# A change to a kernel

A Trainium2 kernel in raw Bass. Each change is traced through the code before it is run; then its result is given, and at the end why.

## The inputs

From the reference program:

~~~python
kernel_name = 'mk_adj_ffn_d1_adj_r2_1af256'
~~~

The reference program's inputs, by name, type and shape:

~~~text
x: float32 [8192, 128]
adj: float32 [8192, 8192]
L0_gnn_gcn_w: float32 [128, 128]
L0_gnn_gcn_b: float32 [128]
L0_gnn_ln_g: float32 [128]
L0_gnn_ln_b: float32 [128]
L0_gnn_w_in: float32 [128, 512]
L0_gnn_conv_w: float32 [256, 4]
L0_gnn_conv_b: float32 [256]
L0_gnn_w_xp: float32 [256, 40]
L0_gnn_w_dt: float32 [8, 256]
L0_gnn_b_dt: float32 [256]
L0_gnn_A_log: float32 [256, 16]
L0_gnn_D_skip: float32 [256]
L0_gnn_w_out: float32 [256, 128]
L0_ffn_W1: float32 [128, 512]
L0_ffn_b1: float32 [512]
L0_ffn_Wg: float32 [512, 8]
L0_ffn_bg: float32 [8]
L0_ffn_Wd: float32 [8, 512, 128]
L0_ffn_bd: float32 [8, 128]
~~~

## The kernel

This version passes the check below. Parts that the changes do not touch are left out, as marked.

~~~python
from contextlib import ExitStack
import concourse.bass as bass
from concourse import mybir
P = 128
T = 512
SLOTS = 16
GROUP = 2
RING = 4
BC_RING = 4
EPS = 1e-5
TAPS = 4
EXPERTS = 8
PICKS = 4
# ... lines 14 to 31 stand in the diff
F32R = mybir.dt.float32r
# ... lines 33 to 37 left out
COLS = {}
# ... lines 39 to 44 left out
def gnn_mamba_moe(nc, x_rows, x_cols, adj, vecs, consts, sel, gcn_w, w_in, w_xp, w_dt, w_out, W1, Wg, Wd, bd, out):
    J = x_rows.shape[1]
    N = x_cols.shape[1]
    TILES = N // T
    GROUPS = J // GROUP
    BLOCKS = T // P
    BATCHES = TILES - 4
    SPACE = EXPERTS * 2048
    assert TILES % 2 == 0 and TILES >= 6 and GROUPS % RING == 0 and GROUP * GROUPS == J
    with ExitStack() as ctx:
        def sb(name, shape, dt=F32):
            return ctx.enter_context(nc.sbuf_tensor(name, shape, dt))
        def bank(name, n=1):
# ... lines 58 to 60 left out
        ident, center, mean = const_sb[:, 0, :], const_sb[:, 1, :], const_sb[:, 2, :]
        gcn_sb = sb("gcn_sb", [P, P])
        win_sb = sb("win_sb", [P, 4, P])
        w1_sb = sb("w1_sb", [P, 4, P])
        wxp_sb = sb("wxp_sb", [P, 2, P])
        wdt_sb = sb("wdt_sb", [40, 2, P])
# ... lines 67 to 70 left out
        eps_col = sb("eps_col", [P, 1])
        fold, bg_col = sb("fold", [P, EXPERTS]), sb("bg_col", [P, 1])
        nodes = sb("nodes", [P, J, P])
        ring = sb("ring", [P, RING, GROUP, T])
        front_a = sb("front_a", [P, T])
        front_b = sb("front_b", [P, T])
        conv_in = sb("conv_in", [P, 2, TAPS - 1 + T])
        z_sb = sb("z_sb", [P, 2, 2, T])
        u_sb = sb("u_sb", [P, 2, T])
        soft = sb("soft", [P, 2, T])
        dt_sb = sb("dt_sb", [P, 2, 2, T])
        dtu_sb = sb("dtu_sb", [P, 2, T])
        low_sb = sb("low_sb", [40, T])
        rows_sb = sb("rows_sb", [2 * SLOTS, T])
        bc_ring = sb("bc_ring", [P, BC_RING, 2, T])
        bc_dram = nc.dram_tensor("bc_dram", (2, SLOTS, 2, T), F32)
        decay = sb("decay", [P, 2, 2, T])
        hidden = sb("hidden", [P, 2, 2, T])
        h_c = sb("h_c", [P, 2, 2, T])
        state = sb("state", [P, 2, SLOTS])
        y_sum = sb("y_sum", [P, 2, T])
        y_gated = soft
        x_tile = sb("x_tile", [P, BLOCKS, P])
        xn_cols = soft[:, 0]
        H = sb("H", [P, 4, T])
# ... lines 96 to 151 left out
        ps_adj = bank("ps_adj")
        inject = bank("inject", 2)
        ps_f = bank("ps_f", 2)
        ps_y = bank("ps_y")
        ps_e = bank("ps_e", 2)
        x_flat = x_rows.rearrange("p j c -> (p j) c")
        def vec(name, j=0, n=1):
            first = COLS[name][0] + j
            return vec_sb[:, first:first + n]
        def scratch(e, n):
            return (hidden, h_c)[e].rearrange("p a b n -> p (a b n)")[:, 0:n * P].rearrange("p (j d) -> p j d", d=P)
        def h_bank(k):
            return (ps_e[:, 0], ps_e[:, 1], ps_y[:, 0], ps_f[:, 1])[k]
        def lane_of(f):
            return ((front_a, H3, ps_f), (bt_sb, H2, ps_e))[f % 2]
        def rows_of(f):
            return (got[:, 0], got[:, 1], got_late[:, 0], got_late[:, 1], got[:, 0])[f]
        def experts_of(f):
# ... lines 170 to 177 stand in the diff
            return ap.unsqueeze(2).broadcast_to([P, EXPERTS, PICKS])
        def over_turns(ap):
            return ap.rearrange("p e m -> p (e m)").unsqueeze(1).broadcast_to([P, PICKS, EXPERTS * PICKS])
# ... lines 181 to 185 left out
        def sem(name, per=1):
# ... lines 187 to 191 left out
        ring_in = [sem(f"ring_in{r}") for r in range(RING)]
        adj_used = sem("adj_used", GROUPS)
# ... lines 194 to 197 left out
        node_sum, node_cen, node_sq, node_var, node_ready = (
            sem("node_sum"), sem("node_cen"), sem("node_sq"), sem("node_var"), sem("node_ready"))
        node_ln, node_rstd = sem("node_ln"), sem("node_rstd")
        agg_ready, gcn_done, gcn_ready = sem("agg_ready"), sem("gcn_done"), sem("gcn_ready")
        cen_done, sq_ready, var_done = sem("cen_done"), sem("sq_ready"), sem("var_done")
        ln_ready, rstd_ready, hn_ready = sem("ln_ready"), sem("rstd_ready"), sem("hn_ready")
        xz_done, xz_ready, tail_ready = sem("xz_done", 4), sem("xz_ready", 4), sem("tail_ready")
        conv_first, conv_step = sem("conv_first", 2), sem("conv_step", 2 * (TAPS - 1))
        u_ready, dbc_done = sem("u_ready"), sem("dbc_done")
        rows_ready, low_ready, rows_out = sem("rows_ready"), sem("low_ready"), sem("rows_out", 16)
        bc_in = [sem(f"bc_in{k}", 16 * SLOTS // BC_RING) for k in range(BC_RING)]
        dt_done, abs_ready, relu_ready, exp_ready, soft_ready, dt_ready, dtu_ready = (
            sem("dt_done", 2), sem("abs_ready", 2), sem("relu_ready", 2), sem("exp_ready", 2), sem("soft_ready", 2),
            sem("dt_ready"), sem("dtu_ready"))
        decay_ready, inject_ready, scan_ready = (
            sem("decay_ready", SLOTS), sem("inject_ready", SLOTS), sem("scan_ready", SLOTS))
        hc_ready, state_ready, y_step = sem("hc_ready", SLOTS), sem("state_ready", SLOTS), sem("y_step", SLOTS)
# ... lines 215 to 219 left out
        h_done, h_ready, logit_done = sem("h_done", 4), sem("h_ready", 4), sem("logit_done")
# ... lines 221 to 231 left out
        class Count:
            def __init__(self, eng, i):
                self.eng, self.i = eng, i
            def value(self, s, d, n):
                v = (self.i + d) * PER[s.name] + n
                return v if v > 0 else None
            def landed(self, pair, d, r):
                self.wait(pair[r], d, 16 * PICKS - 8 * PICKS * r)
            def wait(self, s, d, n):
                v = self.value(s, d, n)
                if v is not None:
# ... lines 243 to 262 stand in the diff
                return ((0, s + 1),) if mamba else ()
# ... lines 264 to 266 left out
        def _(sp):
            def small_weights():
                sp.wait_ge(pad_ready, 1)
# ... lines 270 to 295 left out
            def body(i, p, adjacency, front, mamba, ffn, scatter, batch, late):
                c = Count(sp, i)
                q = 1 - p
                if i == TILES - 2:
                    sp.wait_ge(adj_used, GROUPS * TILES)
                    sp.dma_start(wd_dense, Wd).then_inc(dense_in, 16)
# ... lines 302 to 312 stand in the diff
                        fill_first_blocks()
                    if i == 3 and s % 2 == 0:
                        expert_row(s // 2)
                    if s == 0 and i == 4:
                        sp.wait_ge(table_in, 16 * 2 * EXPERTS)
                        sp.wait_ge(part_step, 6)
                        sp.dma_start(wd_rows.ap()[:, 0:3, 4 * P:],
                                     bd_parts[:].bitcast(F32)).then_inc(part_in, 16)
                    if s == 9 and batch:
                        sp.wait_ge(zero_in, 16)
# ... lines 323 to 330 left out
                    if s == 13 and i == TILES - 1:
                        fill_behind_tails()
                        c.wait(scat_in, -1, 16 * BLOCKS)
                        sp.wait_ge(swept, 16 * EXPERTS)
# ... lines 335 to 337 left out
                        late_experts(0, -2)
# ... lines 339 to 345 stand in the diff
                            dma.wait_op(x1_ready, used, "sem-ge")
                        dma.then_inc(x_in, 16)
            def late_rows(f):
                sp.wait_ge(flush_step, 15 * f + 15)
                load_rows(rows_of(f), 2 + f, row_late[f])
            def late_experts(f, d):
                if d is not None:
                    Count(sp, BATCHES + f).wait(by_done, d, PICKS)
# ... lines 354 to 366 left out
        def _(pool):
# ... lines 368 to 381 left out
            def scatter_out(r, j):
                nc.gpsimd.indirect_dma_start(
# ... lines 384 to 390 stand in the diff
                for s in range(SLOTS):
                    if late and s in out_slots:
                        c.wait(o_ready, -5, PICKS + 1)
                    if scatter and s == 1:
# ... lines 395 to 399 left out
                    if fast and s in (6, 7):
                        c.wait(dest_step, -1, 5)
                        c.wait(xn_ready, -1, BLOCKS)
                        c.wait(id_step, -1, 1)
# ... lines 404 to 415 stand in the diff
                    if scatter and s in ((1, 2) if fast else (1, 2, 3, 4)):
# ... lines 417 to 431 left out
        def _(act):
# ... lines 433 to 437 left out
            for e in range(9):
# ... lines 439 to 444 left out
                if e:
                    act.wait_ge(node_var, e)
                    rstd = row_rstd[:, (e - 1) * part:e * part]
                    nc.scalar.activation(rstd, rstd, ACT.Ln, bias=eps_col[:, 0:1], scale=1.0 / P).then_inc(node_ln, 1)
                    act.wait_ge(node_ln, e)
                    nc.scalar.activation(rstd, rstd, ACT.Exp, scale=-0.5).then_inc(node_rstd, 1)
# ... lines 451 to 454 left out
            nc.scalar.copy(xz_bias[:], ps_y[:, 0, 0:4]).then_inc(start_a, 1)
            act.wait_ge(start_a, 2)
            act.wait_ge(start_v, 12)
# ... lines 458 to 515 stand in the diff
                                             ).then_inc(ln2_ready, 1)
                        c.wait(ln2_ready, -1, 1)
                        nc.scalar.activation(rstd2[:], rstd2[:], ACT.Exp, scale=-0.5).then_inc(rstd2_ready, 1)
                    if ffn and s == (2 if fast else 5):
                        c.wait(stat_step, -1, 2 * BLOCKS + 1)
                        for b in range(BLOCKS):
                            nc.scalar.activation(xn_rows[:, q, b], x1_rows[:, q, b], ACT.Identity,
                                                 bias=shift[:, b:b + 1], scale=rstd2[:, b:b + 1]).then_inc(xn_ready, 1)
                    if ffn and s == (3 if fast else 6):
# ... lines 525 to 559 stand in the diff
                            nc.scalar.activation(H[:, k], h_bank(k), ACT.Gelu, bias=vec("b1", k)
                                                 ).then_inc(h_ready, 1)
# ... lines 562 to 574 stand in the diff
                        c.wait(bt_done, -4, 1)
                        c.wait(bh_done, -5, 4)
                        nc.scalar.copy(bt_sb[:], ps_e[:, 0]).then_inc(bt_ready, 1)
                    if front and s == f[11]:
                        c.wait(wout_done, 0, 0)
# ... lines 580 to 597 stand in the diff
                    if batch and s in ((6, 7) if fast else (11, 13)):
# ... lines 599 to 666 left out
        def _(dve):
# ... lines 668 to 789 left out
            def residual(c, q):
# ... lines 791 to 793 left out
                nc.vector.tensor_tensor(x1_rows[:, q], ps_y[:, 0].rearrange("p (b c) -> p b c", b=BLOCKS),
                                        x_tile[:], ALU.add).then_inc(x1_ready, 1)
# ... lines 796 to 802 left out
            def norm_shift(c):
                c.wait(rstd2_ready, -1, 1)
# ... lines 805 to 816 stand in the diff
                c.wait(gate_step, -1, 0)
                sums_of = ps_y[:, 0, 0:BLOCKS * EXPERTS].rearrange("p (b e) -> p b e", b=BLOCKS)
# ... lines 819 to 822 left out
            def probability(c, q):
                c.wait(gate_step, -1, 2)
                nc.vector.scalar_tensor_tensor(out=pick[:], in0=logit[:], scalar=0.0,
                                               in1=over_blocks(vec("desc", 0, EXPERTS)), op0=ALU.is_ge,
                                               op1=ALU.mult).then_inc(gate_step, 1)
# ... lines 828 to 835 left out
# ... lines 836 to 854 stand in the diff
# ... lines 855 to 859 left out
                    if batch and s == 1:
                        c.wait(dest_step, -2, 5)
                        c.wait(ctrl_step, -5, 10)
                        c.landed(row_in, -6, p)
                        c.landed(wd_in, -6, p)
                        control(c, -4, p, False)
                    if ffn and not fast and s == 3:
                        residual(c, q)
# ... lines 868 to 904 stand in the diff
                        logits_below_max(c)
                    if ffn and not fast and s == 14:
# ... lines 907 to 922 left out
                    if batch and s == (9 if fast else 15):
# ... lines 924 to 939 stand in the diff
                b, half = u // 2, u % 2
                dve.wait_ge(unit_done, u + 1)
                for n in range(4):
                    e = 4 * half + n
# ... lines 944 to 978 left out
        def _(pe):
            def product(dst, pairs):
                for n, (stationary, moving) in enumerate(pairs):
                    last = nc.tensor.matmul(dst, stationary, moving, start=(n == 0), stop=(n == len(pairs) - 1))
                return last
# ... lines 984 to 1015 left out
            def logit_parts():
                for k in range(4):
                    last = product(ps_y[P // 4 * k:P // 4 * (k + 1), 0], [(wg_sb[:, k], H[:, k])])
                last.then_inc(part_logits, 1)
            def logits():
                for b in range(BLOCKS):
                    last = product(ps_y[:, 0, b * EXPERTS:(b + 1) * EXPERTS],
                                   [(front_b[:, b * P:(b + 1) * P], fold[:])])
                last.then_inc(logit_done, 1)
            def logit_parts_of(c):
# ... lines 1026 to 1032 stand in the diff
                for s in range(SLOTS):
                    if ffn and s == 1 and i <= 4:
                        c.wait(y_ready, -1, 1)
# ... lines 1036 to 1065 stand in the diff
                        residual_product()
                    if ffn and s == (3 if fast else 5):
# ... lines 1068 to 1099 stand in the diff
                            logit_parts_of(c)
                        c.wait(cols_ready, -1, 1)
                        logits()
                    if batch and s == (5 if fast else 9):
                        c.landed(row_in, -4, p)
                        c.wait(h_ready, -1, 4)
# ... lines 1106 to 1201 left out
def kernel(**inputs):
# ... lines 1203 to 1207 left out
    x, adj = a["x"], a["adj"]
    N, D = x.shape
    J = N // P
# ... lines 1211 to 1220 left out
        first, n = COLS[name]
        vecs[:, first:first + n] = v
    eye = np.eye(P, dtype=np.float32)
    mean = np.full((P, P), 1.0 / P, np.float32)
# ... lines 1225 to 1230 left out
    for first in (0, 32, 64):
# ... lines 1232 to 1254 left out
~~~

## The check

Each version is built for the chip and then run in the instruction-level simulator with its race detector on. The run must end, and the outputs must be finite and agree with the reference within bounds. A version can fail by a data race, a semaphore race, a deadlock, NaN or inf, wrong values, a read of memory that it has not written, or a refusal by the build. The simulator fills memory that was never written with NaN and refuses most reads of bytes that still belong to an earlier tile. The race detector takes semaphore waits and drains, with what follows from them, as order. Queue order serves between TensorE's matmuls and transposes, except in the row-tile case below; on another engine it does not order a compute instruction's write after an earlier compute instruction's read, whatever the distance. It also counts as data races, when nothing orders them, two engines on one PSUM bank and 32-partition quadrant, reads included; two matmuls from different row tiles of one tiling mode into one bank and quadrant; and two Pool instructions in which different Q7 cores both read or both write the same 16 partitions, the cores being counted from each operand's start partition. A wait on an engine's compute instruction covers its earlier compute instructions. Most reads of SBUF or PSUM bytes last written under another tensor's name are refused, padding included.

## Change 1, to the kernel above

~~~diff
--- before.py
+++ after.py
@@ -14,18 +14,23 @@
 FLUSH = 5
 REC = 2 * P + 2
 OUT_SLOTS = (0, 10, 11, 12)
-EVEN = (2,) * SLOTS
 SHARE = (3, 3, 2, 3, 2, 2, 2, 1, 2, 2, 0, 3, 2, 3, 0, 2)
-MAIN = {-2: EVEN, -1: (0, 1, 1, 0, 0, 1, 0, 0, 5, 1, 0, 1, 1, 1, 1, 0),
-        0: (0, 0, 0, 0, 0, 0, 0, 3, 2, 2, 3, 2, 2, 3, 3, 3),
-        1: (0, 0, 0, 2, 2, 2, 2, 2, 2, 2, 2, 2, 2, 2, 2, 2),
-        2: (0, 0, 2, 2, 2, 2, 2, 2, 2, 2, 2, 2, 2, 2, 2, 2),
-        3: (0, 3, 2, 2, 2, 2, 2, 2, 2, 2, 2, 2, 2, 2, 2, 3)}
-LEAD = {0: (4, 3, 3, 3, 3, 3), 1: (4, 3, 2), 2: (3, 3), 3: (4,)}
-FRONT = {0: (7, 7, 7, 7, 8, 8, 9, 10, 11, 12, 12, 13, 14, 15, 15, 15),
-         1: (2, 2, 3, 3, 4, 5, 6, 7, 8, 9, 10, 11, 12, 13, 14, 15),
-         2: (2, 2, 3, 3, 4, 5, 6, 7, 8, 9, 10, 11, 12, 13, 14, 15),
-         3: (1, 1, 2, 3, 4, 5, 6, 7, 8, 9, 10, 11, 12, 13, 14, 15)}
+PLAN = {-3: ((0, 0, (1,) * SLOTS),),
+        -2: ((0, 16, (0, 1, 1, 0, 0, 1, 0, 0, 5, 1, 0, 1, 1, 1, 1, 1)),),
+        -1: ((0, 30, (2,)), (1, 0, (0, 1, 1, 1, 1, 1, 1, 1, 2, 1, 2, 1, 2, 2, 2, 2))),
+        0: ((1, 21, (3, 3, 3, 2)), (2, 0, (0, 0, 0, 0, 0, 0, 0, 0, 0, 1, 1, 1, 1, 2, 2, 2))),
+        1: ((2, 10, (4, 4, 4, 3, 4, 3)), (3, 0, (0, 0, 0, 0, 0, 0, 0, 2, 1, 2, 2, 2, 2, 2, 2, 2))),
+        2: ((3, 17, (4, 4, 4, 3)), (4, 0, (0, 0, 0, 0, 2, 2, 2, 2, 2, 2, 2, 2, 2, 2, 2, 2))),
+        3: ((4, 24, (4, 4)), (5, 0, (0, 0, 2, 2, 2, 2, 2, 2, 2, 2, 2, 2, 2, 2, 2, 2))),
+        4: ((5, 28, (4,)), (6, 0, (0, 3, 2, 3, 2, 2, 2, 1, 2, 2, 0, 3, 2, 3, 0, 2))),
+        5: ((6, 29, (3,)), (7, 0, (0, 3, 2, 3, 2, 2, 2, 1, 2, 2, 1, 3, 2, 3, 0, 2))),
+        6: ((7, 30, (2,)), (8, 0, (1, 3, 2, 3, 2, 2, 2, 1, 2, 2, 1, 3, 2, 3, 1, 2)))}
+FRONT = {-1: (1, 1, 2, 3, 4, 4, 5, 6, 8, 9, 10, 11, 12, 13, 14, 15),
+         0: (4, 4, 5, 6, 7, 7, 8, 9, 11, 12, 12, 13, 14, 15, 15, 15),
+         1: (7, 7, 8, 8, 9, 9, 10, 11, 12, 13, 13, 14, 14, 15, 15, 15),
+         2: (5, 5, 6, 6, 7, 7, 8, 9, 10, 11, 11, 12, 13, 14, 15, 15),
+         3: (3, 3, 4, 4, 5, 5, 6, 7, 8, 9, 10, 11, 12, 13, 14, 15),
+         4: (1, 1, 2, 3, 4, 5, 6, 7, 8, 9, 10, 11, 12, 13, 14, 15)}
 ALU = mybir.AluOpType
 ACT = mybir.ActivationFunctionType
 F32 = mybir.dt.float32
@@ -170,8 +175,12 @@
             return (wd_ring[:, 0], wd_ring[:, 1], wd_late, wd_ring[:, 0], wd_ring[:, 1])[f]
         def dense_bank(n):
             return (ps_adj[:, 0], inject[:, 0], inject[:, 1], ps_y[:, 0])[n]
-        def over_halves(ap):
-            return ap.unsqueeze(1).broadcast_to([P, 2, T])
+        def over_halves(ap, w):
+            return ap[:, 0:w].unsqueeze(1).broadcast_to([P, 2, w])
+        def width(m):
+            return T // 2 if m < 2 else T
+        def columns_of(m):
+            return slice(T // 2, T) if m == 1 else slice(0, width(m))
         def over_experts(ap):
             return ap.unsqueeze(2).broadcast_to([P, BLOCKS, EXPERTS])
         def over_picks(ap):
@@ -243,20 +252,18 @@
                     self.eng.wait_ge(s, v)
         def stages(i):
             live = lambda k: 0 <= k < TILES
-            return dict(adjacency=live(i + 2), front=live(i + 1), mamba=live(i), ffn=live(i - 1), scatter=live(i - 2),
+            step = lambda m: 0 <= m <= TILES
+            return dict(adjacency=step(i + 3), front=step(i + 2), mamba=step(i + 1), ffn=live(i - 1), scatter=live(i - 2),
                         batch=0 <= i - 4 < BATCHES, late=0 <= i - 5 < BATCHES)
         def bodies(eng, body):
-            for i in range(-2, TILES):
+            for i in range(-3, TILES):
                 body(i, i % 2, **stages(i))
         def groups_at(i, s):
-            found, tile = [], i + 1
-            for table in (LEAD, MAIN):
-                counts = table.get(i, () if table is LEAD else SHARE)
-                if 0 <= tile < TILES and counts:
-                    first = GROUPS - sum(counts) if table is LEAD else 0
+            found = []
+            for tile, first, counts in PLAN.get(i, ((i + 2, 0, SHARE),)):
+                if tile < TILES:
                     at = first + sum(counts[:s])
                     found += [(tile, g) for g in range(at, at + (counts[s] if s < len(counts) else 0))]
-                tile += 1
             return found
         def next_state(s, mamba, front):
             if s + 1 < SLOTS:
@@ -302,11 +309,19 @@
                     sp.dma_start(bd_cells, bd[0:BLOCKS * EXPERTS].rearrange("p b c -> p (b c)")).then_inc(dense_in, 16)
                 for s in range(SLOTS):
                     for tile, g in groups_at(i, s):
-                        dma = sp.dma_start(ring[:, g % RING], adj[tile, g])
-                        used = tile * GROUPS + g - RING + 1
-                        if used > 0:
-                            dma.wait_op(adj_used, used, "sem-ge")
-                        dma.then_inc(ring_in[g % RING], 16)
+                        if tile == 0:
+                            half, pair = g // (GROUPS // 2), 2 * (g % (GROUPS // 2))
+                            part = ring[:, g % RING].rearrange("p a (b n) -> p (a b) n", b=2)
+                            for n in range(2):
+                                dma = sp.dma_start(part[:, GROUP * n:GROUP * (n + 1)],
+                                                   adj[0, pair + n, :, :, half * T // 2:(half + 1) * T // 2])
+                                if g >= RING:
+                                    dma.wait_op(adj_used, g - RING + 1, "sem-ge")
+                                dma.then_inc(ring_in[g % RING], 16)
+                        else:
+                            dma = sp.dma_start(ring[:, g % RING], adj[tile, g])
+                            dma.wait_op(adj_used, tile * GROUPS + g - RING + 1, "sem-ge")
+                            dma.then_inc(ring_in[g % RING], 16)
                         if (tile, g) == (0, RING - 1):
                             small_weights()
                     if i == 1 and s == 0:
@@ -339,7 +354,7 @@
                         late_experts(1, -2)
                         late_rows(2)
                         late_experts(2, None)
-                    if s == (8 if ffn and not front else SLOTS - 1) and mamba:
+                    if s == (8 if ffn and not front else SLOTS - 1) and i >= 0:
                         used = c.value(x1_ready, 0, 0)
                         dma = sp.dma_start(x_tile[:], x_flat[i * T:(i + 1) * T, :].rearrange("(b p) c -> p b c", p=P))
                         if used is not None:
@@ -384,7 +399,7 @@
                     out=out, out_offset=bass.IndirectOffsetOnAxis(ap=out_at[:, r, j:j + 1], axis=0),
                     in_=o_sb[:, r, j], in_offset=None, bounds_check=N - 1, oob_is_err=False).then_inc(out_in[r], 16)
             def body(i, p, adjacency, front, mamba, ffn, scatter, batch, late):
-                c = Count(pool, i)
+                c, st, w = Count(pool, i), Count(pool, i + 1), width(i + 1)
                 q = 1 - p
                 fast = ffn and not front
                 out_slots = (0, 3, 4, 5) if fast else OUT_SLOTS
@@ -404,12 +419,12 @@
                         for b in (2 * s - 12, 2 * s - 11):
                             scatter_rows(q, b)
                     if mamba:
-                        c.wait(scan_ready, 0, s + 1)
+                        st.wait(scan_ready, 0, s + 1)
                         for d, t in next_state(s, mamba, front):
-                            c.wait(inject_ready, d, t + 1)
-                        c.wait(y_step, 0, s - 1)
-                        nc.gpsimd.tensor_tensor(h_c[:, s % 2], hidden[:, s % 2],
-                                                over_halves(bc_ring[:, s % BC_RING, 1]), ALU.mult
+                            st.wait(inject_ready, d, t + 1)
+                        st.wait(y_step, 0, s - 1)
+                        nc.gpsimd.tensor_tensor(h_c[:, s % 2, :, 0:w], hidden[:, s % 2, :, 0:w],
+                                                over_halves(bc_ring[:, s % BC_RING, 1], w), ALU.mult
                                                 ).then_inc(hc_ready, 1)
                     if late and s in out_slots:
                         scatter_out(q, out_slots.index(s))
@@ -458,58 +473,63 @@
             def logit_columns(c, front):
                 c.wait(part_logits, -1, 1)
                 if front:
-                    c.wait(hn_ready, 1, 1)
+                    c.wait(hn_ready, 2, 1)
                 nc.scalar.activation(front_b[:], ps_y[:, 0], ACT.Identity, bias=bg_col[:, 0:1]).then_inc(cols_ready, 1)
             def body(i, p, adjacency, front, mamba, ffn, scatter, batch, late):
-                c = Count(act, i)
+                c, st = Count(act, i), Count(act, i + 1)
                 q = 1 - p
                 fast = ffn and not front
+                last, w = width(i + 1), width(i + 2)
+                z_of = z_sb[:, max(i + 1, 0) % 2, :, columns_of(i + 2)]
                 f = FRONT.get(i, range(SLOTS))
                 def keep_state(s):
-                    for d, t, live in ((0, s - 1, mamba), (-1, SLOTS - 1, ffn)):
+                    for d, t, live in ((0, s - 1, mamba), (-1, SLOTS - 1, mamba and i >= 0)):
                         if live and (t >= 0 if d == 0 else s == 0):
-                            c.wait(scan_ready, d, t + 1)
-                            nc.scalar.copy(state[:, :, t:t + 1], hidden[:, t % 2, :, T - 1:T]).then_inc(state_ready, 1)
+                            end = width(i + 1 + d)
+                            st.wait(scan_ready, d, t + 1)
+                            nc.scalar.copy(state[:, :, t:t + 1], hidden[:, t % 2, :, end - 1:end]).then_inc(state_ready, 1)
                 def exp_decay(s):
                     for d, t in next_state(s, mamba, front):
-                        c.wait(dt_ready, d, 1)
-                        c.wait(scan_ready, d, t - 1)
+                        n = width(i + 1 + d)
+                        st.wait(dt_ready, d, 1)
+                        st.wait(scan_ready, d, t - 1)
                         for h in range(2):
-                            exp = nc.scalar.activation(decay[:, t % 2, h], dt_sb[:, p if d == 0 else q, h], ACT.Exp,
+                            exp = nc.scalar.activation(decay[:, t % 2, h, 0:n], dt_sb[:, q if d == 0 else p, h, 0:n], ACT.Exp,
                                                        scale=negA[:, h, t:t + 1])
                         exp.then_inc(decay_ready, 1)
                 def fetch_rows(s):
-                    for d, t in ((0, s + 2), (1, s + 2 - SLOTS)):
-                        if (mamba if d == 0 else front) and 0 <= t < SLOTS:
+                    for d, t in ((0, s + 2), (1, s + (4 if i == -2 else 2) - SLOTS)):
+                        if (mamba if d == 0 else front) and 0 <= t < (SLOTS if d == 0 else 2):
+                            n = width(i + 1 + d)
                             if t == 0:
-                                c.wait(rows_out, d, 16)
-                            c.wait(hc_ready, d, t - BC_RING + 1)
-                            act.dma_start(bc_ring[:, t % BC_RING],
-                                          bc_dram.ap()[p if d == 0 else q, t:t + 1].broadcast_to([P, 2, T])
+                                st.wait(rows_out, d, 16)
+                            st.wait(hc_ready, d, t - BC_RING + 1)
+                            act.dma_start(bc_ring[:, t % BC_RING, :, 0:n],
+                                          bc_dram.ap()[q if d == 0 else p, t:t + 1, :, 0:n].broadcast_to([P, 2, n])
                                           ).then_inc(bc_in[t % BC_RING], 16)
                 for s in range(SLOTS):
                     keep_state(s)
                     fetch_rows(s)
-                    ahead = (i in FRONT or fast) and s < SLOTS - 1
+                    ahead = (i in FRONT and mamba or fast) and s < SLOTS - 1
                     if ahead:
                         exp_decay(s)
                     if front and s == f[0]:
-                        c.wait(adj_used, 1, GROUPS)
-                        c.wait(xz_done, 1, 0)
-                        nc.scalar.copy(front_a[:], ps_adj[:, 0]).then_inc(agg_ready, 1)
+                        c.wait(adj_used, 1, GROUPS // 2 if i == -2 else GROUPS)
+                        st.wait(xz_done, 1, 0)
+                        nc.scalar.copy(front_a[:, 0:w], ps_adj[:, 0, 0:w]).then_inc(agg_ready, 1)
                     if front and s == f[1]:
-                        c.wait(gcn_done, 1, 1)
+                        st.wait(gcn_done, 1, 1)
                         c.wait(logit_done, -2, 1)
-                        nc.scalar.activation(front_b[:], ps_f[:, 0], ACT.Relu, bias=vec("gcn_b")
+                        nc.scalar.activation(front_b[:, 0:w], ps_f[:, 0, 0:w], ACT.Relu, bias=vec("gcn_b")
                                              ).then_inc(gcn_ready, 1)
                     if front and s == f[2]:
-                        c.wait(cen_done, 1, 1)
-                        nc.scalar.activation(front_a[:], ps_f[:, 0], ACT.Square).then_inc(sq_ready, 1)
+                        st.wait(cen_done, 1, 1)
+                        nc.scalar.activation(front_a[:, 0:w], ps_f[:, 0, 0:w], ACT.Square).then_inc(sq_ready, 1)
                     if front and s == f[3]:
-                        c.wait(var_done, 1, 1)
-                        nc.scalar.activation(front_b[:], ps_f[:, 1], ACT.Ln, bias=eps_col[:, 0:1]).then_inc(ln_ready, 1)
-                        c.wait(ln_ready, 1, 1)
-                        nc.scalar.activation(front_b[:], front_b[:], ACT.Exp, scale=-0.5).then_inc(rstd_ready, 1)
+                        st.wait(var_done, 1, 1)
+                        nc.scalar.activation(front_b[:, 0:w], ps_f[:, 1, 0:w], ACT.Ln, bias=eps_col[:, 0:1]).then_inc(ln_ready, 1)
+                        st.wait(ln_ready, 1, 1)
+                        nc.scalar.activation(front_b[:, 0:w], front_b[:, 0:w], ACT.Exp, scale=-0.5).then_inc(rstd_ready, 1)
                     if ffn and s == (2 if fast else 4):
                         c.wait(stat_step, -1, 2 * BLOCKS)
                         nc.scalar.activation(rstd2[:], moments[:, :, 1], ACT.Ln, bias=eps_col[:, 0:1]
@@ -525,35 +545,35 @@
                         c.wait(xt_done, -1, 1)
                         nc.scalar.copy(xn_cols, ps_y[:, 0]).then_inc(xt_ready, 1)
                     if front and s == f[6]:
-                        c.wait(conv_step, 1, 0)
-                        nc.scalar.copy(conv_in[:, :, 0:TAPS - 1], conv_in[:, :, T:T + TAPS - 1]
+                        st.wait(conv_step, 1, 0)
+                        nc.scalar.copy(conv_in[:, :, 0:TAPS - 1], conv_in[:, :, last:last + TAPS - 1]
                                        ).then_inc(tail_ready, 1)
-                        c.wait(tail_ready, 1, 1)
+                        st.wait(tail_ready, 1, 1)
                         for h in range(2):
-                            c.wait(xz_done, 1, h + 1)
-                            nc.scalar.activation(conv_in[:, h, TAPS - 1:], ps_f[:, h], ACT.Identity,
+                            st.wait(xz_done, 1, h + 1)
+                            nc.scalar.activation(conv_in[:, h, TAPS - 1:TAPS - 1 + w], ps_f[:, h, 0:w], ACT.Identity,
                                                  bias=xz_bias[:, h:h + 1]).then_inc(xz_ready, 1)
                     if front and s == f[7]:
-                        c.wait(y_step, 0, 1)
+                        st.wait(y_step, 0, 1)
                         for h in range(2):
-                            c.wait(xz_ready, 1, h + 1)
-                            nc.scalar.activation(u_sb[:, h], conv_in[:, h, 0:T], ACT.Identity,
+                            st.wait(xz_ready, 1, h + 1)
+                            nc.scalar.activation(u_sb[:, h, 0:w], conv_in[:, h, 0:w], ACT.Identity,
                                                  bias=vec("conv_b", h), scale=vec("conv_w", TAPS * h)
                                                  ).then_inc(conv_first, 1)
                     if front and s == f[7]:
                         c.wait(y_ready, -1, 1)
                         for h in range(2):
-                            c.wait(xz_done, 1, h + 3)
-                            nc.scalar.activation(z_sb[:, q, h], ps_f[:, h], ACT.Identity,
+                            st.wait(xz_done, 1, h + 3)
+                            nc.scalar.activation(z_of[:, h], ps_f[:, h, 0:w], ACT.Identity,
                                                  bias=xz_bias[:, h + 2:h + 3]).then_inc(xz_ready, 1)
                     middle = not ahead and (s in (8, 11, 13))
                     if middle:
                         exp_decay(s)
                     if front and s == f[8]:
-                        c.wait(conv_step, 1, 2 * (TAPS - 1))
-                        nc.scalar.activation(u_sb[:], u_sb[:], ACT.Silu).then_inc(u_ready, 1)
-                        c.wait(xz_ready, 1, 4)
-                        nc.scalar.activation(z_sb[:, q], z_sb[:, q], ACT.Silu)
+                        st.wait(conv_step, 1, 2 * (TAPS - 1))
+                        nc.scalar.activation(u_sb[:, :, 0:w], u_sb[:, :, 0:w], ACT.Silu).then_inc(u_ready, 1)
+                        st.wait(xz_ready, 1, 4)
+                        nc.scalar.activation(z_of, z_of, ACT.Silu)
                     if ffn and s == (4 if fast else 8):
                         for k in range(4) if fast else (3, 0, 1, 2):
                             c.wait(h_done, -1, k + 1 if fast else 4)
@@ -562,13 +582,14 @@
                     if front and s == f[8] or ffn and s == (4 if fast else 8):
                         act.preload_act_table_set(EXP_LN_SET)
                     if front and s == f[9]:
-                        c.wait(dbc_done, 1, 1)
-                        c.wait(rows_out, 1, 0)
-                        nc.scalar.copy(rows_sb[:], ps_f[96:128, 0]).then_inc(rows_ready, 1)
-                        c.wait(dt_done, 1, 0)
-                        nc.scalar.copy(low_sb[:], ps_f[0:40, 0]).then_inc(low_ready, 1)
-                        c.wait(rows_ready, 1, 1)
-                        act.dma_start(bc_dram.ap()[q].rearrange("s h n -> h s n"), rows_sb[:]).then_inc(rows_out, 16)
+                        st.wait(dbc_done, 1, 1)
+                        st.wait(rows_out, 1, 0)
+                        nc.scalar.copy(rows_sb[:, 0:w], ps_f[96:128, 0, 0:w]).then_inc(rows_ready, 1)
+                        st.wait(dt_done, 1, 0)
+                        nc.scalar.copy(low_sb[:, 0:w], ps_f[0:40, 0, 0:w]).then_inc(low_ready, 1)
+                        st.wait(rows_ready, 1, 1)
+                        act.dma_start(bc_dram.ap()[p, :, :, 0:w].rearrange("s h n -> h s n"), rows_sb[:, 0:w]
+                                      ).then_inc(rows_out, 16)
                     if ffn and fast and s == 5:
                         logit_columns(c, front)
                     if batch and s == (5 if fast else 10):
@@ -580,18 +601,18 @@
                         if ffn:
                             c.wait(h_done, -1, 4)
                         for h in range(2):
-                            c.wait(dt_done, 1, h + 1)
-                            nc.scalar.activation(soft[:, h], ps_f[:, 1 - h], ACT.Abs, bias=vec("b_dt", h)
+                            st.wait(dt_done, 1, h + 1)
+                            nc.scalar.activation(soft[:, h, 0:w], ps_f[:, 1 - h, 0:w], ACT.Abs, bias=vec("b_dt", h)
                                                  ).then_inc(abs_ready, 1)
-                            nc.scalar.activation(dt_sb[:, q, h], ps_f[:, 1 - h], ACT.Relu, bias=vec("b_dt", h)
+                            nc.scalar.activation(dt_sb[:, p, h, 0:w], ps_f[:, 1 - h, 0:w], ACT.Relu, bias=vec("b_dt", h)
                                                  ).then_inc(relu_ready, 1)
                     if front and s == f[12]:
                         for h in range(2):
-                            c.wait(abs_ready, 1, h + 1)
-                            nc.scalar.activation(soft[:, h], soft[:, h], ACT.Exp, scale=-1.0).then_inc(exp_ready, 1)
+                            st.wait(abs_ready, 1, h + 1)
+                            nc.scalar.activation(soft[:, h, 0:w], soft[:, h, 0:w], ACT.Exp, scale=-1.0).then_inc(exp_ready, 1)
                         for h in range(2):
-                            c.wait(exp_ready, 1, h + 1)
-                            nc.scalar.activation(soft[:, h], soft[:, h], ACT.Ln, bias=1.0).then_inc(soft_ready, 1)
+                            st.wait(exp_ready, 1, h + 1)
+                            nc.scalar.activation(soft[:, h, 0:w], soft[:, h, 0:w], ACT.Ln, bias=1.0).then_inc(soft_ready, 1)
                     if ffn and s == (6 if fast else 13):
                         c.wait(gate_step, -1, 2)
                         nc.scalar.activation(expo[:], logit[:], ACT.Exp).then_inc(expo_ready, 1)
@@ -805,12 +826,15 @@
                 c.wait(xn_ready, -2, BLOCKS)
                 nc.vector.scalar_tensor_tensor(out=shift[:], in0=moments[:, :, 0], scalar=-1.0, in1=rstd2[:],
                                                op0=ALU.mult, op1=ALU.mult).then_inc(stat_step, 1)
+            def last_state(m):
+                t, cols, st = SLOTS - 1, columns_of(m), Count(dve, m)
+                st.wait(hc_ready, 0, t + 1)
+                st.wait(y_step, 0, t)
+                nc.vector.tensor_tensor(y_sum[:, :, cols], y_sum[:, :, cols], h_c[:, t % 2, :, 0:width(m)], ALU.add
+                                        ).then_inc(y_step, 1)
             def gated(c, q):
-                t = SLOTS - 1
-                c.wait(hc_ready, -1, t + 1)
-                c.wait(y_step, -1, t)
-                nc.vector.tensor_tensor(y_sum[:], y_sum[:], h_c[:, t % 2], ALU.add).then_inc(y_step, 1)
-                c.wait(y_step, -1, SLOTS)
+                last_state(c.i)
+                c.wait(y_step, 0, SLOTS)
                 nc.vector.tensor_tensor(y_gated[:], y_sum[:], z_sb[:, q], ALU.mult).then_inc(y_ready, 1)
             def logits_below_max(c):
                 c.wait(logit_done, -1, 1)
@@ -836,19 +860,20 @@
                 nc.vector.tensor_tensor(pick_bf[:], over_blocks(vec("desc", 0, EXPERTS)),
                                         over_experts(top[:, 1]), ALU.is_equal).then_inc(gate_step, 1)
             def body(i, p, adjacency, front, mamba, ffn, scatter, batch, late):
-                c = Count(dve, i)
+                c, st, w, ahead = Count(dve, i), Count(dve, i + 1), width(i + 1), width(i + 2)
+                cols = columns_of(i + 1)
                 q = 1 - p
                 fast = ffn and not front
                 f = FRONT.get(i, range(SLOTS))
                 for s in range(SLOTS):
                     if mamba:
-                        c.wait(decay_ready, 0, s + 1)
-                        c.wait(inject_ready, 0, s + 1)
-                        c.wait(hc_ready, 0, s - 1)
-                        c.wait(state_ready, 0, s - 1)
+                        st.wait(decay_ready, 0, s + 1)
+                        st.wait(inject_ready, 0, s + 1)
+                        st.wait(hc_ready, 0, s - 1)
+                        st.wait(state_ready, 0, s - 1)
                         for h in range(2):
-                            scan = nc.vector.tensor_tensor_scan(hidden[:, s % 2, h], decay[:, s % 2, h],
-                                                                inject[:, h], state[:, h, s:s + 1],
+                            scan = nc.vector.tensor_tensor_scan(hidden[:, s % 2, h, 0:w], decay[:, s % 2, h, 0:w],
+                                                                inject[:, h, 0:w], state[:, h, s:s + 1],
                                                                 ALU.mult, ALU.add)
                         scan.then_inc(scan_ready, 1)
                     if scatter and s == 0:
@@ -868,37 +893,41 @@
                     if ffn and not fast and s == 4:
                         norm_shift(c)
                     if front and s == f[4]:
-                        c.wait(rstd_ready, 1, 1)
-                        nc.vector.tensor_tensor(front_a[:], ps_f[:, 0], front_b[:], ALU.mult).then_inc(hn_ready, 1)
+                        st.wait(rstd_ready, 1, 1)
+                        nc.vector.tensor_tensor(front_a[:, 0:ahead], ps_f[:, 0, 0:ahead], front_b[:, 0:ahead], ALU.mult).then_inc(hn_ready, 1)
                     if front and s == f[13]:
-                        c.wait(soft_ready, 1, 2)
-                        c.wait(relu_ready, 1, 2)
-                        nc.vector.tensor_tensor(dt_sb[:, q], dt_sb[:, q], soft[:], ALU.add).then_inc(dt_ready, 1)
+                        st.wait(soft_ready, 1, 2)
+                        st.wait(relu_ready, 1, 2)
+                        nc.vector.tensor_tensor(dt_sb[:, p, :, 0:ahead], dt_sb[:, p, :, 0:ahead], soft[:, :, 0:ahead],
+                                                ALU.add).then_inc(dt_ready, 1)
+                    if i == 0 and s == 0:
+                        last_state(0)
                     if ffn and s == 0:
                         gated(c, q)
                     if mamba and s == 1:
-                        c.wait(hc_ready, 0, 1)
-                        c.wait(u_ready, 0, 1)
+                        st.wait(hc_ready, 0, 1)
+                        st.wait(u_ready, 0, 1)
                         c.wait(y_ready, 0, 0)
                         for h in range(2):
                             step = nc.vector.scalar_tensor_tensor(
-                                out=y_sum[:, h], in0=u_sb[:, h], scalar=vec("D", h), in1=h_c[:, 0, h],
+                                out=y_sum[:, h, cols], in0=u_sb[:, h, 0:w], scalar=vec("D", h), in1=h_c[:, 0, h, 0:w],
                                 op0=ALU.mult, op1=ALU.add)
                         step.then_inc(y_step, 1)
                     if mamba and s > 1:
-                        c.wait(hc_ready, 0, s)
-                        c.wait(y_step, 0, s - 1)
-                        nc.vector.tensor_tensor(y_sum[:], y_sum[:], h_c[:, (s - 1) % 2], ALU.add).then_inc(y_step, 1)
+                        st.wait(hc_ready, 0, s)
+                        st.wait(y_step, 0, s - 1)
+                        nc.vector.tensor_tensor(y_sum[:, :, cols], y_sum[:, :, cols], h_c[:, (s - 1) % 2, :, 0:w], ALU.add
+                                                ).then_inc(y_step, 1)
                     if front and s == f[7]:
                         for k in range(1, TAPS):
                             for h in range(2):
                                 if k == 1:
-                                    c.wait(conv_first, 1, h + 1)
+                                    st.wait(conv_first, 1, h + 1)
                                 else:
-                                    c.wait(conv_step, 1, 2 * (k - 2) + h + 1)
+                                    st.wait(conv_step, 1, 2 * (k - 2) + h + 1)
                                 nc.vector.scalar_tensor_tensor(
-                                    out=u_sb[:, h], in0=conv_in[:, h, k:k + T], scalar=vec("conv_w", TAPS * h + k),
-                                    in1=u_sb[:, h], op0=ALU.mult, op1=ALU.add).then_inc(conv_step, 1)
+                                    out=u_sb[:, h, 0:ahead], in0=conv_in[:, h, k:k + ahead],
+                                    scalar=vec("conv_w", TAPS * h + k), in1=u_sb[:, h, 0:ahead], op0=ALU.mult, op1=ALU.add).then_inc(conv_step, 1)
                     if fast and s == 1:
                         norm_shift(c)
                     if ffn and s == (5 if fast else 12):
@@ -924,16 +953,18 @@
                         c.landed(row_in, -4, p)
                         finish(c, -4, p, got[:, p], ps_e[:, 1])
                     if front and s == f[15]:
-                        c.wait(inject_ready, 0, SLOTS)
-                        c.wait(dt_ready, 1, 1)
-                        c.wait(u_ready, 1, 1)
-                        nc.vector.tensor_tensor(dtu_sb[:], dt_sb[:, q], u_sb[:], ALU.mult
+                        st.wait(inject_ready, 0, SLOTS)
+                        st.wait(dt_ready, 1, 1)
+                        st.wait(u_ready, 1, 1)
+                        nc.vector.tensor_tensor(dtu_sb[:, :, 0:ahead], dt_sb[:, p, :, 0:ahead], u_sb[:, :, 0:ahead], ALU.mult
                                                 ).then_inc(dtu_ready, 1)
                     for d, t in next_state(s, mamba, front):
-                        c.wait(dtu_ready, d, 1)
-                        c.wait(bc_in[t % BC_RING], d, 16 * (t // BC_RING + 1))
-                        c.wait(scan_ready, d, t)
-                        nc.vector.tensor_tensor(inject[:], dtu_sb[:], over_halves(bc_ring[:, t % BC_RING, 0]),
+                        n = width(i + 1 + d)
+                        st.wait(dtu_ready, d, 1)
+                        st.wait(bc_in[t % BC_RING], d, 16 * (t // BC_RING + 1))
+                        st.wait(scan_ready, d, t)
+                        nc.vector.tensor_tensor(inject[:, :, 0:n], dtu_sb[:, :, 0:n],
+                                                over_halves(bc_ring[:, t % BC_RING, 0], n),
                                                 ALU.mult).then_inc(inject_ready, 1)
             bodies(dve, body)
             def combine(u):
@@ -1026,7 +1057,7 @@
                 c.wait(h_ready, -1, 4)
                 logit_parts()
             def body(i, p, adjacency, front, mamba, ffn, scatter, batch, late):
-                c = Count(pe, i)
+                c, st, w = Count(pe, i), Count(pe, i + 1), width(i + 2)
                 q = 1 - p
                 fast = ffn and not front
                 f = FRONT.get(i, range(SLOTS))
@@ -1036,30 +1067,40 @@
                         c.wait(dest_step, -1, 0)
                         residual_product()
                     for tile, g in groups_at(i, s):
-                        if (tile, g) == (0, GROUPS // 4):
+                        if (tile, g) == (0, GROUPS // 8):
                             bias_product()
                         if g == 0 and tile > 0:
-                            pe.wait_ge(agg_ready, tile)
-                        pe.wait_ge(ring_in[g % RING], (tile * (GROUPS // RING) + g // RING + 1) * 16)
-                        if tile == 0 and g % (GROUPS // 8) == 0:
-                            pe.wait_ge(node_ready, g // (GROUPS // 8) + 1)
-                        for m in (GROUP * g, GROUP * g + 1):
-                            last = nc.tensor.matmul(ps_adj[:, 0], nodes[:, m], ring[:, g % RING, m % GROUP],
-                                                    start=(m == 0), stop=(m == J - 1))
+                            pe.wait_ge(agg_ready, tile + 1)
+                        if (tile, g) == (0, GROUPS // 2):
+                            pe.wait_ge(agg_ready, 1)
+                        landed = tile * (GROUPS // RING) + g // RING + 1
+                        pe.wait_ge(ring_in[g % RING], 16 * (landed + min(landed, GROUPS // RING)))
+                        if tile == 0 and g < GROUPS // 2 and g % 2 == 0:
+                            pe.wait_ge(node_ready, g // 2 + 1)
+                        if tile == 0:
+                            first = 2 * GROUP * (g % (GROUPS // 2))
+                            part = ring[:, g % RING].rearrange("p a (b n) -> p (a b) n", b=2)
+                            for m in range(2 * GROUP):
+                                last = nc.tensor.matmul(ps_adj[:, 0, 0:T // 2], nodes[:, first + m], part[:, m],
+                                                        start=(first + m == 0), stop=(first + m == J - 1))
+                        else:
+                            for m in (GROUP * g, GROUP * g + 1):
+                                last = nc.tensor.matmul(ps_adj[:, 0], nodes[:, m], ring[:, g % RING, m % GROUP],
+                                                        start=(m == 0), stop=(m == J - 1))
                         last.then_inc(adj_used, 1)
                     if front and s == f[0]:
-                        if i == -1:
+                        if i == -2:
                             pe.wait_ge(start_a, 2)
                             pe.wait_ge(start_v, 12)
-                        c.wait(agg_ready, 1, 1)
-                        c.wait(dt_ready, 1, 0)
-                        product(ps_f[:, 0], [(gcn_sb[:], front_a[:])]).then_inc(gcn_done, 1)
+                        st.wait(agg_ready, 1, 1)
+                        st.wait(dt_ready, 1, 0)
+                        product(ps_f[:, 0, 0:w], [(gcn_sb[:], front_a[:, 0:w])]).then_inc(gcn_done, 1)
                     if front and s == f[1]:
-                        c.wait(gcn_ready, 1, 1)
-                        product(ps_f[:, 0], [(center, front_b[:])]).then_inc(cen_done, 1)
+                        st.wait(gcn_ready, 1, 1)
+                        product(ps_f[:, 0, 0:w], [(center, front_b[:, 0:w])]).then_inc(cen_done, 1)
                     if front and s == f[2]:
-                        c.wait(sq_ready, 1, 1)
-                        product(ps_f[:, 1], [(mean, front_a[:])]).then_inc(var_done, 1)
+                        st.wait(sq_ready, 1, 1)
+                        product(ps_f[:, 1, 0:w], [(mean, front_a[:, 0:w])]).then_inc(var_done, 1)
                     if ffn and s == 2 and i > 4:
                         c.wait(y_ready, -1, 1)
                         c.wait(dest_step, -1, 0)
@@ -1068,32 +1109,32 @@
                         c.wait(xn_ready, -1, BLOCKS)
                         token_columns(q)
                     if front and s == f[5]:
-                        c.wait(hn_ready, 1, 1)
+                        st.wait(hn_ready, 1, 1)
                         for k in range(2):
-                            product(ps_f[:, k], [(win_sb[:, k], front_a[:])]).then_inc(xz_done, 1)
+                            product(ps_f[:, k, 0:w], [(win_sb[:, k], front_a[:, 0:w])]).then_inc(xz_done, 1)
                     if front and s == f[6]:
                         for k in range(2):
-                            c.wait(xz_ready, 1, k + 1)
-                            product(ps_f[:, k], [(win_sb[:, 2 + k], front_a[:])]).then_inc(xz_done, 1)
+                            st.wait(xz_ready, 1, k + 1)
+                            product(ps_f[:, k, 0:w], [(win_sb[:, 2 + k], front_a[:, 0:w])]).then_inc(xz_done, 1)
                     if ffn and s == (4 if fast else 7):
                         c.wait(xt_ready, -1, 1)
                         c.wait(bh_ready, -5, 4)
                         c.wait(o_ready, -5, PICKS + 1)
                         for k in range(4):
                             if k == 3:
-                                c.wait(xz_ready, 1 if front else 0, 4 if front else 0)
+                                st.wait(xz_ready, 1 if front else 0, 4 if front else 0)
                             product(h_bank(k), [(w1_sb[:, k], xn_cols)]).then_inc(h_done, 1)
                     if front and s == f[8]:
-                        c.wait(u_ready, 1, 1)
-                        product(ps_f[:, 0], [(wxp_sb[:, h], u_sb[:, h]) for h in range(2)]
+                        st.wait(u_ready, 1, 1)
+                        product(ps_f[:, 0, 0:w], [(wxp_sb[:, h], u_sb[:, h, 0:w]) for h in range(2)]
                                 ).then_inc(dbc_done, 1)
                     if front and s == f[9]:
-                        c.wait(low_ready, 1, 1)
+                        st.wait(low_ready, 1, 1)
                         if ffn:
                             c.wait(h_ready, -1, 1)
-                        c.wait(rows_ready, 1, 1)
+                        st.wait(rows_ready, 1, 1)
                         for h in range(2):
-                            product(ps_f[:, 1 - h], [(wdt_sb[32 * h:32 * h + 8, h], low_sb[32 * h:32 * h + 8])]
+                            product(ps_f[:, 1 - h, 0:w], [(wdt_sb[32 * h:32 * h + 8, h], low_sb[32 * h:32 * h + 8, 0:w])]
                                     ).then_inc(dt_done, 1)
                     if ffn and s == (5 if fast else 11):
                         if fast:
~~~

### Trace

1. The diff, in order.
- Constants: MAIN and LEAD become PLAN, a list of (tile, first group, counts) per body. FRONT gets new rows, and body -2 falls back to `range(SLOTS)`.
- Helpers: `over_halves(ap, w)`, `width`, `columns_of`. Tile 0 becomes two steps of 256 columns.
- `stages`, `bodies`, `groups_at`: bodies run from -3. Mamba works on step i+1, front on step i+2.
- SP: tile 0 goes through two DMAs per ring slot, touching `ring`, `adj_used`, `ring_in`. The x_tile load is gated by `i >= 0`.
- Pool: `h_c` on w columns, counted with `st`.
- ACT: state, decay, bc_ring fetch and all front stages move to `st` and sliced widths. The `ps_adj` copy keeps `c` for `adj_used`.
- DVE: scan, y_sum, `last_state`, conv, dtu and inject are sliced.
- PE: tile 0 matmuls write `ps_adj[:, 0, 0:T // 2]`. Waits on `agg_ready`, `ring_in` and `node_ready` are reworked, and the front products are sliced.

2. Does PLAN cover every group once? SHARE sums to 32, so GROUPS = 32 and J = 64. Tile 0: sixteen ones give 0..15. Body -2 sums to 14, giving 16..29, and body -1 gives 30, 31. Tile 1: 21 + 11 = 32. Tile 2: 10 + 22 = 32. Tile 3: 17 + 15 = 32. Tile 4: 24 + 8 = 32. Tile 5: 28 + 4. Tile 6: 29 + 3. Tile 7: 30 + 2. Tile 8: 32. From body 7 the default is tile i+2 with SHARE. Closed by these sums.

3. Ring for tile 0. `part` is [P, 4, 256], and each DMA fills two of its four rows from `adj[0, pair + n, :, :, ...]`, with pair from 0 to 30. Each slot gains 32 per use. PE waits `16 * (landed + min(landed, GROUPS // RING))`: g=0 gives 32, g=31 gives 16*(8+8)=256, and tile 1 g=0 gives 16*(9+8)=272 = 256+16. The Trainium skill (DMA page) warns that in-flight DMAs sharing a semaphore can blur a partial count. Here both DMAs of a use are required in full, and the next use waits for `adj_used` g-3, which follows consumption of that slot. Closed by `dma.wait_op(adj_used, g - RING + 1, "sem-ge")`.

4. Node order. For g < 16 the nodes are 4g..4g+3. `node_ready` is waited at even g as g//2+1, so g=2 asks for part 2 (nodes 8..15) and g=14 for part 8. The start flag is set at g=0 and g=16, stop at g=15 and g=31 (60+3=63). `bias_product` moves from group 8 to group 4, the same node index 16. Its own waits are left out.

5. `ps_adj` reuse as seen from PE. Group 16 overwrites columns 0:256 after `pe.wait_ge(agg_ready, 1)`. Tile 1 group 0 waits for 2, the copies of both steps. Correct in that direction, provided each ACT copy really follows its matmuls.

6. The copy in the other direction: does ACT wait for the sums? The line is `c.wait(adj_used, 1, GROUPS // 2 if i == -2 else GROUPS)`, with `c = Count(act, i)`.
- `value` is `(self.i + d) * PER[s.name] + n`, and `sem("adj_used", GROUPS)` makes PER 32.
- Body 0: 1*32+32 = 64, the end of tile 1. Right.
- Body -1: 0*32+32 = 32, the end of tile 0. Right.
- Body -2: (-2+1)*32+16 = -16. `return v if v > 0 else None`, so `wait` emits nothing.
The wait that should demand 16 is absent.

7. Is the copy emitted in body -2? `front=step(i + 2)` is step(0), true. `FRONT.get(-2, range(SLOTS))` gives f[0] = 0, so at s=0 ACT issues `nc.scalar.copy(front_a[:, 0:w], ps_adj[:, 0, 0:w])` with w = 256. The neighbouring `st.wait(xz_done, 1, 0)` has value (-1+1)*4+0 = 0, also no wait.

8. Could something earlier on ACT order it after PE group 15?
- Body -3 has mamba, front and ffn false. `keep_state` and `fetch_rows` do nothing, and `ahead` is false because mamba is false.
- In body -2, slot 0, `keep_state` has no live entry. `fetch_rows` has t = 0+4-16, negative.
- Before the bodies ACT waits `start_a` 2 and `start_v` 12. `start_a` receives ACT's own xz_bias copy from `ps_y`. That copy takes the bias product, which PE issues before group 4, and a wait on it covers at most groups 0..3. The printed lines show no start wait that is raised after group 15.
- The node loop runs from ACT and DVE to PE through `node_ready`. It releases PE group 14 but tells ACT nothing about PE.
So groups 4..15, and group 15 in particular, are unordered with the copy.

9. What are the two accesses? PE accumulates into `ps_adj[:, 0, 0:256]` on 128 partitions, and ACT reads the same bytes. The Trainium skill (PSUM page) states that the chip does not arbitrate TensorE and ScalarE on one bank and quadrant but raises PSUM_COLLISION. The check counts this as a data race. The PE wait on `agg_ready` 1 orders only group 16 after the copy, never the copy after group 15. On a chip a partial sum could also be copied, giving wrong values later.

10. Remaining places. Parities: mamba of step i+1 reads `dt_sb[:, q]`, front of step i+2 writes `p`. This agrees. `z_of` uses tile max(i+1, 0) % 2: bodies -2 and -1 fill both halves of z_sb[0], and `gated` in body 1 reads q = 0. Closed.

11. y_sum: step 0 adds slots 0..14 in body -1 and closes with `last_state(0)` in body 0. Step 1 writes columns 256:512 and closes with `last_state(1)` inside `gated` in body 1. `c.wait(y_step, 0, SLOTS)` is 16+16 = 32, both steps. Closed.

12. State and conv tail. After step 0 `end` is 256, so column 255 is copied. In body -1 `last = width(0)` = 256, so the conv tail comes from 256:259, the last three of the 3+256 written columns. In body -2 the tail copy reads the same columns, whose initialisation is left out, so nothing is concluded there.

13. Fetch ordering: in body -2 rows 0 and 1 are fetched at s=12 and s=13, after f[9]=9 wrote `bc_dram` and `rows_out`. `st.wait(rows_out, 1, 16)` is 16. Closed.

14. Weighing: deadlock has no support, since the faulty line removes a wait. The unordered ACT read against PE accumulation in `ps_adj` is present on every schedule, because no semaphore path from group 15 reaches the copy. Wrong values would be its consequence on a chip. The forecast is a data race on the `ps_adj` bank in body -2.

Verdict before the run: it fails with a data race (chance of passing: 4 in 100).

### Result

The version failed with a data race.

~~~text
PsumBankConflict: PSUM bank conflict (core 0): Activation READ(ps_adj) and the earlier PE WRITE(ps_adj) both use PSUM bank 0, partitions 0-31, and nothing orders them: the earlier instruction is PE instruction #54 and engine Activation is only synchronized with PE instructions through #20.
Prior Instruction I-13567 :  PE Matmult out=[dt.float32@ps_adj_set:[[512, 128], [1, 256]]] in=[dt.float32@ring_set+256:[[4096, 128], [1, 256]], dt.float32@nodes_set+6272:[[8192, 128], [1, 128]]] start_tensor_calc=False stop_tensor_calc=False tile_size=(128, 128) tile_position=(0, 0) 
Current Instruction I-4398 : ACT TensorCopy wait:S[start_v]>=12 out=[dt.float32@front_a_set:[[512, 128], [1, 256]]] in=[dt.float32@ps_adj_set:[[512, 128], [1, 256]]]  update:S[agg_ready]++1
  Fil
~~~

## Trying a fix

Step 6 found it: the `adj_used` wait vanishes in body -2. The message's `ps_adj` read is that copy; its PE write, `nodes_set+6272`, is node 49, group 12. ACT's cover ends at #20, before #54. The distance must become 2 there, demanding 16.

~~~diff
--- before.py
+++ after.py
@@ -515,5 +515,5 @@
                         exp_decay(s)
                     if front and s == f[0]:
-                        c.wait(adj_used, 1, GROUPS // 2 if i == -2 else GROUPS)
+                        c.wait(adj_used, 2 if i == -2 else 1, GROUPS // 2 if i == -2 else GROUPS)
                         st.wait(xz_done, 1, 0)
                         nc.scalar.copy(front_a[:, 0:w], ps_adj[:, 0, 0:w]).then_inc(agg_ready, 1)
~~~

In body -2 the value becomes 0*32+16 = 16, so the copy follows group 15; later bodies keep 32, 64 and so on. No cycle arises: PE issues groups 0 to 15 in body -3 without `agg_ready`, and group 16 still waits for the copy. The remaining risk is a hidden fault, chiefly the first conv tail, read from column 256 instead of 512, whose initialisation is left out. Passing is more likely than not. Chance of passing: 67 in 100.

The patched version deadlocked.

~~~text
DeadlockException: Deadlock detected!
simulate(): machine quiescent with 50 timeline(s) still parked — deadlock:
  core 0 I-13957: parked on DeviceAcquire { device: Engine { engine: PE, component: WAIT_STAGE }, role: OTHER, parts: DeviceParts { mask: 65535, mode: 0 } }
  core 0 I-13957: parked on SemWait { wait: SyncWait { sync_type: semaphore, id: 144, ant_name: Some("xz_ready"), wait_mode: sem_ge_imm, wait_value: Some(16), wait_reg: None }, receive_overhead_ns: 29 }
  core 0 I-13959: parked on DeviceAcquire { device: Engine { engine: PE, component: WAIT_STAGE }, role: OTHER, parts: DeviceParts { mask: 65535, mode: 0 } }
  core 0 I-13960: parked on DeviceAcquire { device: Engine { engine: PE, component: WAIT_STAGE }, role: OTHER, parts: DeviceParts { mask: 65535, mode: 0 } }
[cut]
~~~

### A second try, on top of the first

The first fault is gone; a deadlock it hid shows. PE I-13957 is parked on `xz_ready` at 16; the list is cut after 13960. In body 1 the k == 3 product's `st.wait` yields (1+1+1)*4+4 = 16: all four of step 3. It stands at s == 7, but the new `FRONT[1]` puts PE's `xz_done` products in slots 9 and 10 and ACT's last copy in 11, so PE waits for itself. `FRONT[2]` repeats it: f[6] is 8, the value 20. The wait must stay, since `h_bank(3)` is `ps_f[:, 1]`, which the front still uses. So f[6] and f[7] must not pass slot 7, where the front products precede the ffn one. Rows 3 and 4 obey. The later stages return to the removed rows' slots.

~~~diff
--- before.py
+++ after.py
@@ -28,6 +28,6 @@
 FRONT = {-1: (1, 1, 2, 3, 4, 4, 5, 6, 8, 9, 10, 11, 12, 13, 14, 15),
          0: (4, 4, 5, 6, 7, 7, 8, 9, 11, 12, 12, 13, 14, 15, 15, 15),
-         1: (7, 7, 8, 8, 9, 9, 10, 11, 12, 13, 13, 14, 14, 15, 15, 15),
-         2: (5, 5, 6, 6, 7, 7, 8, 9, 10, 11, 11, 12, 13, 14, 15, 15),
+         1: (7, 7, 7, 7, 7, 7, 7, 7, 8, 9, 10, 11, 12, 13, 14, 15),
+         2: (5, 5, 6, 6, 7, 7, 7, 7, 8, 9, 10, 11, 12, 13, 14, 15),
          3: (3, 3, 4, 4, 5, 5, 6, 7, 8, 9, 10, 11, 12, 13, 14, 15),
          4: (1, 1, 2, 3, 4, 5, 6, 7, 8, 9, 10, 11, 12, 13, 14, 15)}
~~~

Slot 7 now runs f[0] to f[7] in code order on ACT, DVE and PE, so PE issues both product pairs before the k == 3 wait, and ACT reaches 16 and 20 before its Gelu at slot 8. Tile 2's groups end at slot 5 of body 1, tile 3's at slot 3 of body 2, ahead of the copies. What remains is a further fault in later bodies or left-out flush code, whose counts may not fit the extra step. Chance of passing: 73 in 100.

The patched version passed the check.

The run confirms both patches on this schedule, not on a chip. They cure both faults: the wait orders the copy after group 15, and slot 7 breaks the cycle. The second gives up the later slots of `FRONT[1]` from f[2] to f[14] and of `FRONT[2]` from f[6] to f[14]; the moves after f[7] lie outside the cycle. Two points were wrong: "must not pass slot 7" holds for f[6] only, as f[7] = 8 still precedes Gelu; "Slot 7 now runs f[0]" fits row 1, while row 2 starts at 5.

## Why change 1 failed

A read of a finished sum must be ordered after the last matmul of the sum, for example by a wait on it, on a later compute instruction of its engine, or on work that itself waited for one of these; a wait with a count of zero or less orders nothing. In the old kernel front began in body -1, where the same form with GROUPS gave 32.

The rule of the first fault is in the message and in the Trainium skill's PSUM page: a TensorE write and a ScalarE read of one bank and quadrant at once can return wrong data. A chip could also copy a partial sum, so it could be harmed.

The second rule is queue order: an engine that waits for work which stands later in its own queue, or for another engine's work that needs it, never reaches it. The removed `FRONT` rows 1 and 2 had f[6] = 6 and f[7] = 7, so the front products came ahead of the ffn product.

The trace in hindsight. Step 6 decided it and step 8 bounded the ordering; #20 fits its limit of groups 0..3. One step is false: step 14, "deadlock has no support". It weighed only the faulty wait and not the new `FRONT` rows, and the race stopped the first run before the cycle could show. Step 4's bias waits and step 12's initial tail rested on left-out lines; the patched version leaves both as the change made them and passes, which bears them out under the check.

To carry over. When a pipeline gains an earlier body and a helper drops non-positive waits, evaluate every wait at the first body, above all one whose semaphore still counts by tile while its neighbours count by step. When stages move to later slots, check that no engine waits, directly or through another engine, for work it issues later itself.
